# A change to a kernel

A Trainium2 kernel in raw Bass. Each change is traced through the code before it is run; then its result is given, and at the end why.

## The inputs

From the reference program:

~~~python
kernel_name = 'mk_adaln_d1_jaxref_r4_1bcd97'
_drawn_inputs = setup_inputs
def setup_inputs(seed: int=0):
    np.random.seed(seed)
    _w = jnp.asarray
    def _L0_attn_setup():
        import jax, jax.numpy as jnp
        import numpy as np
        B, T, K, H = (2, 512, 256, 16)
        key = jax.random.key(seed)
        ks = jax.random.split(key, 9)
        sc = 0.02
        return {'x': jax.random.normal(ks[0], (B, T, K), dtype=jnp.float32), 'Wq_w': jax.random.normal(ks[1], (K, K), dtype=jnp.float32) * sc, 'Wq_b': jax.random.normal(ks[2], (K,), dtype=jnp.float32) * sc, 'Wk_w': jax.random.normal(ks[3], (K, K), dtype=jnp.float32) * sc, 'Wk_b': jax.random.normal(ks[4], (K,), dtype=jnp.float32) * sc, 'Wv_w': jax.random.normal(ks[5], (K, K), dtype=jnp.float32) * sc, 'Wv_b': jax.random.normal(ks[6], (K,), dtype=jnp.float32) * sc, 'Wo_w': jax.random.normal(ks[7], (K, K), dtype=jnp.float32) * sc, 'Wo_b': jax.random.normal(ks[8], (K,), dtype=jnp.float32) * sc}
    _L0_attn_in = _L0_attn_setup()
    def _L0_ffn_setup():
        import jax, jax.numpy as jnp
        import numpy as np
        E = 8
        K = 2
        D = 256
        B, N = (4, 1024)
        DC = 128
        key = jax.random.key(seed)
        ks = jax.random.split(key, 6)
        x = jax.random.normal(ks[0], (B, N, D), jnp.float32)
        cond = jax.random.normal(ks[1], (B, N, DC), jnp.float32)
        mask = jnp.ones((B, N), jnp.float32)
        W_shared = jax.random.normal(ks[2], (D, D), jnp.float32) * 0.02
        W_expert = jax.random.normal(ks[3], (D, D), jnp.float32) * 0.02
        W_gate = jax.random.normal(ks[4], (D, E - 1), jnp.float32) * 0.02
        bias = jnp.zeros((D,), jnp.float32)
        return dict(x=x, cond=cond, mask=mask, W_shared=W_shared, W_expert=W_expert, W_gate=W_gate, bias=bias)
    _L0_ffn_in = _L0_ffn_setup()
    _L0_c = _w((lambda *s: np.random.randn(*s).astype(np.float32) * 0.05)(4, 256))
    _L0_wmod = _w((lambda *s: np.random.randn(*s).astype(np.float32) * 0.05)(256, 6 * 256) * 256 ** (-0.5))
    _d = {'L0_attn_x': _L0_attn_in['x'], 'L0_attn_Wq_w': _L0_attn_in['Wq_w'], 'L0_attn_Wq_b': _L0_attn_in['Wq_b'], 'L0_attn_Wk_w': _L0_attn_in['Wk_w'], 'L0_attn_Wk_b': _L0_attn_in['Wk_b'], 'L0_attn_Wv_w': _L0_attn_in['Wv_w'], 'L0_attn_Wv_b': _L0_attn_in['Wv_b'], 'L0_attn_Wo_w': _L0_attn_in['Wo_w'], 'L0_attn_Wo_b': _L0_attn_in['Wo_b'], 'L0_ffn_cond': _L0_ffn_in['cond'], 'L0_ffn_mask': _L0_ffn_in['mask'], 'L0_ffn_W_shared': _L0_ffn_in['W_shared'], 'L0_ffn_W_expert': _L0_ffn_in['W_expert'], 'L0_ffn_W_gate': _L0_ffn_in['W_gate'], 'L0_ffn_bias': _L0_ffn_in['bias'], 'L0_c': _L0_c, 'L0_wmod': _L0_wmod}
    _x0 = _d['L0_attn_x']
    _d['L0_attn_x'] = jax.random.normal(jax.random.fold_in(jax.random.key(seed), 1), (4, 1024, 256), dtype=_x0.dtype)
    del _x0
    return _d
def setup_inputs(seed=0):
    import zlib
    import numpy as np
    out = dict(_drawn_inputs(seed))
    spreads = {'L0_ffn_bias': (0.0, 0.31)}
    factors = {'L0_attn_Wq_w': 8.0,
     'L0_attn_Wq_b': 8.0,
     'L0_attn_Wk_w': 8.0,
     'L0_attn_Wk_b': 8.0,
     'L0_attn_Wv_w': 8.0,
     'L0_attn_Wv_b': 8.0,
     'L0_attn_Wo_w': 8.0,
     'L0_attn_Wo_b': 8.0,
     'L0_ffn_W_gate': 8.0}
    for name, (base, spread) in spreads.items():
        noise = np.random.default_rng([zlib.crc32(name.encode()), seed]).standard_normal(out[name].shape)
        drawn = base * np.exp(spread * noise) if base else spread * noise
        out[name] = jnp.asarray(drawn.astype(out[name].dtype))
    for name, factor in factors.items():
        out[name] = (out[name] * factor).astype(out[name].dtype)
    return out
~~~

## The kernel

This version passes the check below. Parts that the changes do not touch are left out, as marked.

~~~python
from contextlib import ExitStack
import concourse.bass as bass
from concourse import mybir
from concourse.alu_op_type import AluOpType as ALU
ACT = mybir.ActivationFunctionType
AX = mybir.AxisListType
F32 = mybir.dt.float32
BF16 = mybir.dt.bfloat16
P = 128
B, T, D = 4, 1024, 256
H, DH = 16, 16
NB = T // P
KT = D // P
CH = 512
NC = T // CH
HG = 4
NG = H // HG
E_GATE = 7
LN_EPS = 1e-5
GATE_FLOOR = 0.25
SCORE_SCALE = 1.0 / D ** 0.5
MASKED = -3.0e38
Q_PARTS = (0, 0, 1, 1, 0, 2)
K_PARTS = (0, 1, 0, 1, 2, 0)
ROWS = DH * len(Q_PARTS)
MROWS = 3
MOD_SA, MOD_CA, MOD_GA, MOD_SB, MOD_CB, MOD_GB = range(6)
def max_tiles():
    tiles = []
    for i in range(NB):
        for half in range(2):
            keys = min((i + 1) * P - half * CH, CH)
            if keys <= 0:
                continue
            heads = max(n for n in (1, 2, 4) if n * keys <= CH)
            for h in range(0, HG, heads):
                tiles.append((i, half, h, heads, half * CH, keys))
    return tiles
def units():
    out = []
    for c in range(NC):
        for j in range((c + 1) * CH // P):
            first = max(c * CH, j * P)
            out.append((c, j, first, (c + 1) * CH - first, j * P >= c * CH))
    return out
MAX_TILES = max_tiles()
UNITS = units()
NMT, NU = len(MAX_TILES), len(UNITS)
NEXP = 2 * NU
NDIAG = sum(u[4] for u in UNITS)
NP_BUF = 3
CHUNK_END = [sum(u[0] <= c for u in UNITS) for c in range(NC)]
NSU = NG * NU
ON_ACT = ("on", "h", "qk", "bc")
def tiles_of_batch():
    at = [(n if n < 2 else 2 * n, ("v", n)) for n in range(NB // 2)]
    for t in range(NG):
        for c in range(NC):
            if (t, c) != (NG - 1, NC - 1):
                at.append((NU * t + CHUNK_END[c] + 2, ("turn", t, c)))
    at += [(WINDOWS[t][1], ("m", t)) for t in range(1, NG)]
    return at
def tiles_of_last():
    at = [(0, ("turn", NG - 1, NC - 1))]
    at += [(1 + i, ("on", i)) for i in range(NB)]
    at += [(2 + i, ("wo", i)) for i in range(NB)]
    at += [(12 + i // 2, ("h", 1, i)) for i in range(4)]
    at += [(14, ("gate",))]
    at += [(18 + i // 2, ("ffn", i)) for i in range(NB)]
    return at
def tiles_of_next():
    at = [(22 + i // 2, ("h", 0, i)) for i in range(4)]
    at += [(24 + n + 4 * (n // 4), ("qk", n)) for n in range(8)]
    at += [(WINDOWS[0][1], ("m", 0))]
    return at
def local_of_last():
    at = [(10, ("aggregate", 1))] + [(11, ("normalise", 1, i)) for i in range(2)]
    at += [(13 + i // 2, ("bias", 1, i)) for i in range(NB)]
    at += [(15, ("gate_soft",)), (16, ("gate_top", 0)), (16, ("gate_top", 1)), (17, ("gate_top", 2)),
           (17, ("gate_top", 3))]
    return at
def local_of_next():
    at = [(12 + i // 2, ("stats", i)) for i in range(NB)]
    at += [(18, ("aggregate", 0))] + [(20 + i, ("normalise", 0, i)) for i in range(2)]
    at += [(25 + n + 4 * (n // 4), ("rest", n)) for n in range(8)]
    at += [(26 + n + 4 * (n // 4), ("second_part", n)) for n in range(8)]
    return at
WINDOWS = {1: (0, 9), 2: (9, 20), 3: (20, 32), 0: (34, NSU - 3)}
def max_tiles_by_unit(last):
    by_unit = [[] for _ in range(NSU)]
    for t, (u0, u1) in WINDOWS.items():
        if t == 0 and last:
            continue
        cost = [x[3] * x[5] for x in MAX_TILES]
        widths = [UNITS[u % NU][3] for u in range(u0, u1)]
        done = k = 0
        for u in range(u0, u1):
            share = sum(cost) * sum(widths[:u + 1 - u0]) / sum(widths)
            while k < NMT and done < share - 1e-9:
                done += cost[k]
                by_unit[u].append(("score", t, k))
                k += 1
        assert k == NMT
    return by_unit
def merged(*lists):
    placed = [((k + 0.5) / len(x), n, item) for n, x in enumerate(lists) for k, item in enumerate(x)]
    return [(at, item) for at, n, item in sorted(placed, key=lambda y: y[:2])]
def step_plan(kind):
    tiles = tiles_of_batch()
    local = [(38 + i // 2, ("scale", i)) for i in range(4)] + [(40 + i, ("bias", 0, i)) for i in range(NB)]
    if kind != "first":
        tiles += tiles_of_last()
        local += local_of_last()
    if kind != "last":
        tiles += tiles_of_next()
        local += local_of_next()
    scores = max_tiles_by_unit(kind == "last")
    plan = []
    for u in range(NSU):
        beside = merged(*([x for at, x in sorted(of, key=lambda y: y[0]) if at == u] for of in (tiles, local)),
                        scores[u])
        own = [(0, ("attend", u // NU, u % NU, 0)), (0.35, ("attend", u // NU, u % NU, 1))]
        if u:
            own.append((0.7, ("weigh", (u - 1) // NU, (u - 1) % NU)))
        plan += [x for at, x in sorted(own + beside, key=lambda y: y[0])]
        plan += [("split_max", t) for t, w in WINDOWS.items() if ("score", t, NMT - 1) in scores[u]]
    plan.append(("weigh", NG - 1, NU - 1))
    return plan
def start_plan():
    plan = [("stats", i) for i in range(NB)] + [("aggregate", 0), ("normalise", 0, 0), ("normalise", 0, 1)]
    plan += [("h", 0, i) for i in range(4)] + [("modulation",)]
    for n in range(10):
        plan += [("qk", n)] if n < 8 else []
        plan += [("second_part", n - 2)] if n >= 2 else []
        plan += [("rest", n - 1)] if 1 <= n <= 8 else []
    for k in range(NMT):
        plan += [("score", 0, k)] + [("bc", k // 6 - 1)] * (k % 6 == 0 and 1 <= k // 6 <= B)
    return plan + [("split_max", 0), ("m", 0)]
def end_plan():
    plan = [("turn", NG - 1, NC - 1)]
    for i in range(NB + 1):
        plan += [("on", i)] if i < NB else []
        plan += [("wo", i - 1)] if i else []
    plan += [("aggregate", 1), ("normalise", 1, 0), ("normalise", 1, 1)] + [("bias", 1, i) for i in range(NB)]
    plan += [("h", 1, i) for i in range(4)]
    return plan + [("gate",), ("gate_soft",)] + [("gate_top", i) for i in range(4)] + [("ffn", i) for i in range(NB)]
TILE_KINDS = ("v", "turn", "on", "wo", "h", "gate", "ffn", "qk", "m", "bc", "score")
class Tiles:
    def __init__(self, plan):
        self.order = [x for x in plan if x[0] in TILE_KINDS]
        self.index = {x: n for n, x in enumerate(self.order)}
        self.all, self.act = len(self.order), sum(x[0] in ON_ACT for x in self.order)
        self.dve = self.all - self.act
    def taken(self, tile):
        upto = self.order[:self.index[tile] + 1]
        on_act = tile[0] in ON_ACT
        return on_act, sum((x[0] in ON_ACT) == on_act for x in upto)
START, END = start_plan(), end_plan()
STEPS = {kind: step_plan(kind) for kind in ("first", "middle", "last")}
TILES = {"start": Tiles(START), "end": Tiles(END), **{k: Tiles(p) for k, p in STEPS.items()}}
def counts_before(kind, b):
    start, first, middle, last = (TILES[k] for k in ("start", "first", "middle", "last"))
    def count(what):
        n = {"start": 0, "first": what(start)}
        n["middle"] = (b - 1) * what(middle) + what(start) + what(first)
        n["last"] = (B - 2) * what(middle) + what(start) + what(first)
        n["end"] = n["last"] + what(last)
        return n[kind]
    if kind != "middle":
        b = 1
    return count(lambda t: t.all), count(lambda t: t.act), count(lambda t: t.dve)
def adaln_block(nc, x, wq_t, wk_t, wv_t, wo_t, ws_t, we_t, wgate, bq, bk, bv, bo, bf, c_t, wmod, out):
    with ExitStack() as ctx:
        def sb(name, shape, dt=F32):
            return ctx.enter_context(nc.sbuf_tensor(name, shape, dt))
        def pb(name, shape, dt=F32):
            return ctx.enter_context(nc.psum_tensor(name, shape, dt))
        def sem(name):
            return ctx.enter_context(nc.semaphore(name))
        counted = []
        def counted_sem(name):
            counted.append(sem(name))
            return counted[-1]
        def after(n):
            return n + 1
# ... lines 186 to 210 left out
        ht = sb("ht", [P, KT, T])
# ... lines 212 to 215 left out
        stage = sb("stage", [P, 2, CH])
        rest = sb("rest", [P, 2, CH])
        parts = sb("parts", [P, 2, 3, T], BF16)
        wm = parts[:, :, :, :].rearrange("p w r n -> p (w r n)").bitcast(F32).rearrange("p (k n) -> p k n", k=KT)
        v = sb("v", [P, NB, H, DH + 1])
        qs = [sb(f"qs{t}", [ROWS + MROWS, HG, T], BF16) for t in range(NG)]
        ks = [sb(f"ks{t}", [ROWS + MROWS, HG, T], BF16) for t in range(NG)]
        mpart = sb("mpart", [P, HG, NB, 2])
        mx = sb("mx", [P, HG * NB])
        mrest = sb("mrest", [P, HG * NB])
        m3 = sb("m3", [P, MROWS, HG * NB], BF16)
        mrow = sb("mrow", [MROWS * HG * NB, P], BF16)
        probs = [sb(f"probs{i}", [P, HG, CH]) for i in range(NP_BUF)]
        gsign, gabs = probs[0][0:B, 0, :], probs[0][0:B, 1, :]
        ot = sb("ot", [P, 2, CH])
        rec = sb("rec", [P, NC, CH // P, HG])
        on = sb("on", [P, NB, H, DH])
        ont = sb("ont", [P, 2, KT, P])
        x1 = sb("x1", [P, NB, D])
# ... lines 235 to 248 left out
        scratch = nc.dram_tensor("parts_scratch", [B, 2, 3, D, T], BF16, kind="Internal").ap()
# ... lines 250 to 264 left out
        tile_act = counted_sem("tile_act")
# ... lines 266 to 274 left out
        parts_stored = [counted_sem(f"parts_stored{i}") for i in range(KT)]
        stack_loaded = [counted_sem(f"stack_loaded{t}") for t in range(NG)]
        mrow_loaded = [counted_sem(f"mrow_loaded{t}") for t in range(NG)]
        v_ready = counted_sem("v_ready")
        m_step = counted_sem("m_step")
# ... lines 280 to 292 left out
        N_WLOADS = 12
        G_STEPS = 6 + NB + 4
        xv = x.rearrange("b (n p) d -> b p n d", p=P)
        ov = out.rearrange("b (n p) d -> b p n d", p=P)
        def apart(engine):
            engine.nop(nofuse=True)
        def tile_wait(engine, kind, b, tile):
            engine.wait_ge(tile_mm, after(counts_before(kind, b)[0] + TILES[kind].index[tile] + 1))
        def bank_of(kind, tile):
            n = TILES[kind].index[tile]
            return work[n % 4] if kind in ("start", "end") else ps_x[n % 3][:, :]
        def score_group(b, t):
            return NG * (b + 1) if t == 0 else NG * b + t
        def steps(engine, part):
            part("start", 0)
            part("first", 0)
            with engine.Fori(1, B - 1) as b:
                part("middle", b)
            part("last", B - 1)
            part("end", B)
        def plan_of(kind):
            return {"start": START, "end": END}.get(kind) or STEPS[kind]
        block = ctx.enter_context(nc.Block())
        @block.sync
        def _(sp):
            def at_batch(b):
                return bass.ds(b, 1)
            def load_x(b, dst, loaded):
                sp.dma_start(dst[:, :, :], xv[at_batch(b)].rearrange("o p n d -> (o p) n d")).then_inc(loaded, 16)
            def store_parts(b, mt):
                for which in range(2):
                    sp.wait_ge(p3_ready, after(8 * b + 4 * mt + 2 * which + 2))
                    for part in range(3):
                        sp.dma_start(scratch[at_batch(b), which, part, mt * P:(mt + 1) * P, :]
                                     .rearrange("o p n -> (o p) n"),
                                     parts[:, which, part, :]).then_inc(parts_stored[mt], 16)
            def load_stacks(b, t, later):
                sp.wait_ge(parts_stored[t // 2], after(96 * b + 96))
                if later:
                    apart(sp)
                    sp.wait_ge(st_mm, after(NEXP * (NG * (b - 1) + t + 1)))
                f0 = t * HG * DH
                for which, dst, order in ((0, qs, Q_PARTS), (1, ks, K_PARTS)):
                    for r, part in enumerate(order):
                        src = scratch[at_batch(b), which, part, f0:f0 + HG * DH, :]
                        sp.dma_start(dst[t][r * DH:(r + 1) * DH, :, :],
                                     src.rearrange("o (h d) n -> (o d) h n", d=DH)
                                     ).then_inc(stack_loaded[t], 16)
            def taken(kind, b, tile):
                sp.wait_ge(tile_dve, after(counts_before(kind, b)[2] + TILES[kind].taken(tile)[1]))
            def load_rows(kind, b, batch, t):
                taken(kind, b, ("m", t))
                n = HG * NB
                for r in range(MROWS):
                    sp.dma_start(qs[t][ROWS + r:ROWS + r + 1, :, :].rearrange("o h (i q) -> o (h i) q", q=P),
                                 mrow[r * n:(r + 1) * n, :]).then_inc(mrow_loaded[t], 16)
            def store_out(kind, b, batch, half):
                n0 = half * NB // 2
                taken(kind, b, ("ffn", n0 + NB // 2 - 1))
                sp.dma_start(ov[at_batch(batch), :, n0:n0 + NB // 2, :].rearrange("o p n d -> (o p) n d"),
                             x1[:, n0:n0 + NB // 2, :]).then_inc(out_stored, 16)
            def part(kind, b):
                if kind == "start":
# ... lines 356 to 361 left out
                    return
                if kind == "end":
                    store_out("end", B, B - 1, 0)
                    store_out("end", B, B - 1, 1)
                    return
                last, this, next_ = b - 1, b, b + 1
# ... lines 368 to 411 left out
        def _(pool):
# ... lines 413 to 429 left out
            def scale_weights(kind, b, piece):
                ga = gate_bc[:, bass.ds(b, 1), 0, :]
                gb = gate_bc[:, bass.ds(b, 1), 1, :]
                if piece == 0:
                    if kind == "first":
                        pool.wait_ge(w_loaded, 16 * N_WLOADS)
                        pool.wait_ge(tile_act, after(TILES["start"].taken(("bc", B - 1))[1]))
                    else:
                        pool.wait_ge(tile_dve, after(counts_before(kind, b)[2] + TILES[kind].taken(("ffn", NB - 1))[1]))
                        pool.wait_ge(x1b_ready, after(NB * b))
                        apart(pool)
# ... lines 441 to 451 left out
            def rstd_of(s, b):
                pool.wait_ge(ln_mv[s], after(NB * b + NB))
                apart(pool)
                pool.tensor_scalar(ve[:, :], mv[:, :, 1], LN_EPS, None, ALU.add).then_inc(ln_rstd[s], 1)
                pool.wait_ge(ln_rstd[s], after(2 * b + 1))
                pool.tensor_tensor(rstd[:, :], ve[:, :], nhalf[:, :], ALU.pow).then_inc(ln_rstd[s], 1)
            def add_bias(b, which, i):
                if which == 0 and i == 0:
                    pool.wait_ge(x1_loaded, after(16 * b + 16))
                    pool.wait_ge(gbias_ready, after(2 * b + 2))
                elif which == 1 and i == 0:
                    pool.wait_ge(xn_ready[1], after(NB * b + NB))
                pool.tensor_tensor(x1[:, i, :], x1[:, i, :], gbias[:, which, :],
                                   ALU.add).then_inc(x1b_ready if which else x1_biased, 1)
            def rest_of(kind, step, b, n):
                mt, which, c = n // 4, n // 2 % 2, n % 2
                pool.wait_ge(p1_ready, after(8 * b + n + 1))
                pool.wait_ge(tile_act, after(counts_before(kind, step)[1] + TILES[kind].taken(("qk", n))[1]))
                pool.wait_ge(p3_ready, after(8 * b + max(n - 1, 0)))
                pool.tensor_tensor(rest[:, n % 2, :], stage[:, n % 2, :],
                                   parts[:, which, 0, c * CH:(c + 1) * CH], ALU.subtract).then_inc(r_ready, 1)
            def third_part(b, n):
                mt, which, c = n // 4, n // 2 % 2, n % 2
                pool.wait_ge(p2_ready, after(8 * b + n + 1))
                pool.tensor_tensor(parts[:, which, 2, c * CH:(c + 1) * CH], rest[:, n % 2, :],
                                   parts[:, which, 1, c * CH:(c + 1) * CH], ALU.subtract).then_inc(p3_ready, 1)
            def mask_diagonal(b, t, u):
                pool.wait_ge(exp_done, after(NEXP * (NG * b + t) + 2 * u + 2))
                pr = probs[u % NP_BUF][:, :, 0:P]
                apart(pool)
                pool.affine_select(out=pr, in_=pr, compare_op=ALU.is_ge, fill=0.0, base=0,
                                   pattern=[[0, HG], [1, P]], channel_multiplier=-1).then_inc(diag_done, 1)
            def part(kind, b):
                nxt = 0 if kind == "start" else b + 1
                for what, *arg in plan_of(kind):
# ... lines 487 to 493 left out
                    elif what == "bias":
                        which, i = arg
                        add_bias(b - 1 if which else b, which, i)
                    elif what == "rest":
                        rest_of(kind, b, nxt, *arg)
                    elif what == "second_part":
                        third_part(nxt, *arg)
            consts()
# ... lines 502 to 504 left out
        def _(act):
            def modulate(kind, b, batch, s, i):
                shift, scale = (MOD_SB, MOD_CB) if s else (MOD_SA, MOD_CA)
                k, ch = i // 2, i % 2
                tile_wait(act, kind, b, ("h", s, i))
                apart(act)
                act.activation(ht[:, k, ch * CH:(ch + 1) * CH], bank_of(kind, ("h", s, i)), ACT.Identity,
                               bias=modc[:, shift, k, bass.ds(batch, 1)],
                               scale=modc[:, scale, k, bass.ds(batch, 1)]).then_inc(tile_act, 1)
            def stage_qk(kind, b, batch, n):
# ... lines 515 to 519 left out
                elif n == 0:
                    act.wait_ge(w_loaded, 16 * N_WLOADS)
                tile_wait(act, kind, b, ("qk", n))
                bank = bank_of(kind, ("qk", n))
                act.activation(parts[:, which, 0, c * CH:(c + 1) * CH], bank, ACT.Identity,
                               bias=bqk[:, which, mt:mt + 1]).then_inc(p1_ready, 1)
# ... lines 526 to 528 left out
            def chunk_out(b, t, c):
                act.wait_ge(pv_done, after(NU * (NG * b + t) + CHUNK_END[c]))
                act.activation(ot[:, c, :], ps_o[:, :], ACT.Copy).then_inc(po_evac, 1)
            def exps(kind, b, t, u, pr):
                width = UNITS[u][3]
                if pr == 0 and not (kind == "first" and NU * t + u < NP_BUF):
                    act.wait_ge(pv_done, after(NSU * b + NU * t + u - NP_BUF + 1))
                act.wait_ge(st_mm, after(NEXP * (NG * b + t) + 2 * u + pr + 1))
                act.activation(probs[u % NP_BUF][:, 2 * pr:2 * pr + 2, 0:width], ps_t[pr][:, :, 0:width],
                               ACT.Exp, scale=SCORE_SCALE).then_inc(exp_done, 1)
            def part(kind, b):
                nxt = 0 if kind == "start" else b + 1
                for what, *arg in plan_of(kind):
# ... lines 542 to 552 left out
                    elif what == "h":
# ... lines 554 to 556 left out
                        modulate(kind, b, b - 1 if s else nxt, s, i)
                    elif what == "qk":
                        stage_qk(kind, b, nxt, *arg)
                    elif what == "on":
                        i, = arg
                        tile_wait(act, kind, b, ("on", i))
                        act.activation(ont[:, i % 2, :, :],
                                       bank_of(kind, ("on", i))[:, 0:D].rearrange("p (k n) -> p k n", k=KT),
                                       ACT.Copy).then_inc(tile_act, 1)
                    elif what == "gate_soft":
                        act.wait_ge(g_step, after(G_STEPS * (b - 1) + 3))
                        act.activation(lexp[:, :, :], lexp[:, :, :], ACT.Exp).then_inc(g_exp, 1)
# ... lines 569 to 572 left out
        def _(dve):
            def spread(a, n):
                return a[:, :].rearrange("p (i o) -> p i o", o=1).to_broadcast([P, NB, n])
            def statistics(s, src, i):
                dve.bn_stats(stats[:, i, :], src[:, i, :]).then_inc(ln_stats[s], 1)
            def aggregate(s, batch):
                for i in range(NB):
                    dve.wait_ge(ln_stats[s], after(NB * batch + i + 1))
                    apart(dve)
                    dve.bn_aggr(mv[:, i, :], stats[:, i, :]).then_inc(ln_mv[s], 1)
            def normalise(kind, b, s, half, batch, src):
                dve.wait_ge(ln_rstd[s], after(2 * batch + 2))
                before = counts_before(kind, b)[0]
                if kind in ("middle", "last") and s == 0:
                    before = before + TILES[kind].index[("h", 1, 3)] + 1
                if kind != "start":
                    dve.wait_ge(tile_mm, after(before))
                for i in range(half * NB // 2, (half + 1) * NB // 2):
                    dve.tensor_scalar(xn[:, i, :], src[:, i, :], mv[:, i, 0:1], rstd[:, i:i + 1],
                                      ALU.subtract, ALU.mult).then_inc(xn_ready[s], 1)
            def second_part(batch, n):
                mt, which, c = n // 4, n // 2 % 2, n % 2
                dve.wait_ge(r_ready, after(8 * batch + n + 1))
                dve.tensor_copy(parts[:, which, 1, c * CH:(c + 1) * CH],
                                rest[:, n % 2, :]).then_inc(p2_ready, 1)
            def values(kind, b, n):
                tile_wait(dve, kind, b, ("v", n))
                for i in range(2):
                    ins = dve.tensor_tensor(v[:, 2 * n + i, :, 0:DH],
                                            bank_of(kind, ("v", n))[:, i * D:(i + 1) * D]
                                            .rearrange("p (h d) -> p h d", d=DH),
                                            bv_bc[:, :].rearrange("p (h d) -> p h d", d=DH), ALU.add)
                ins.then_inc(tile_dve, 1)
            def maximum(kind, b, t, k):
                i, half, h0, heads, key0, keys = MAX_TILES[k]
                tile_wait(dve, kind, b, ("score", t, k))
                dve.tensor_reduce(mpart[:, h0:h0 + heads, i, half],
                                  bank_of(kind, ("score", t, k))[:, 0:heads * keys]
                                  .rearrange("p (h n) -> p h n", h=heads),
                                  AX.X, ALU.max).then_inc(tile_dve, 1)
            def split_maxima(kind, b, t):
                g = score_group(-1 if kind == "start" else b, t)
                dve.wait_ge(tile_dve, after(counts_before(kind, b)[2] + TILES[kind].taken(("score", t, NMT - 1))[1]))
                dve.tensor_reduce(mx[:, :], mpart[:, :, :, :].rearrange("p h i a -> p (h i) a"),
                                  AX.X, ALU.max).then_inc(m_step, 1)
# ... lines 618 to 626 left out
            def maxima_rows(kind, b, t):
                tile_wait(dve, kind, b, ("m", t))
                if kind != "start":
                    dve.wait_ge(mrow_loaded[(t - 1) % NG], after(48 * b + 48))
                bank = bank_of(kind, ("m", t))[:, 0:P // 2].bitcast(BF16)
                dve.tensor_copy(mrow[:, :], bank[0:MROWS * HG * NB, :]).then_inc(tile_dve, 1)
            def turn(kind, b, batch, t, c):
                tile_wait(dve, kind, b, ("turn", t, c))
                bank = bank_of(kind, ("turn", t, c))
                dve.reciprocal(rec[:, c, :, :].rearrange("p k h -> p (k h)"),
                               bank.rearrange("p (n r) -> p n r", r=2 * DH)[:, :, DH]).then_inc(rec_ready, 1)
                dve.wait_ge(rec_ready, after(NC * (NG * batch + t) + c + 1))
                k = CH // P
                for j in range(k):
                    ins = dve.tensor_tensor(on[:, k * c + j, HG * t:HG * t + HG, :],
                                            bank[:, j * P:(j + 1) * P].rearrange("p (h r) -> p h r", h=HG)[:, :, 0:DH],
                                            rec[:, c, j, :].rearrange("p (h o) -> p h o", o=1).to_broadcast([P, HG, DH]),
                                            ALU.mult)
                ins.then_inc(tile_dve, 1)
            def output(kind, b, batch, i):
                tile_wait(dve, kind, b, ("wo", i))
                if i == 0:
                    dve.wait_ge(x1_biased, after(NB * batch + NB))
                dve.tensor_tensor(x1[:, i, :], bank_of(kind, ("wo", i))[:, 0:D], x1[:, i, :],
                                  ALU.add).then_inc(tile_dve, 1)
                dve.wait_ge(tile_dve, after(counts_before(kind, b)[2] + TILES[kind].taken(("wo", i))[1]))
                statistics(1, x1, i)
            def linker(batch, done):
                step = [done]
                def link(ins):
                    step[0] += 1
                    ins.then_inc(g_step, 1)
                    dve.wait_ge(g_step, after(G_STEPS * batch + step[0]))
                return link
            def take_logits(kind, b):
                tile_wait(dve, kind, b, ("gate",))
                dve.tensor_copy(logit[:, :, 0:E_GATE],
                                bank_of(kind, ("gate",))[:, 0:8 * NB]
                                .rearrange("p (i e) -> p i e", e=8)[:, :, 0:E_GATE]).then_inc(tile_dve, 1)
            def gate_softmax(kind, b, batch):
                link = linker(batch, 0)
                dve.wait_ge(tile_dve, after(counts_before(kind, b)[2] + TILES[kind].taken(("gate",))[1]))
                link(dve.tensor_reduce(lmax[:, :], logit[:, :, :], AX.X, ALU.max))
                dve.tensor_tensor(lexp[:, :, :], logit[:, :, :], spread(lmax, 8), ALU.subtract).then_inc(g_step, 2)
            def gate_top(batch, piece):
                link = linker(batch, (3, 6, 6 + NB // 2, 6 + NB)[piece])
                if piece == 0:
# ... lines 674 to 688 left out
            def finish(kind, b, batch, i):
                if i == 0:
                    dve.wait_ge(x1b_ready, after(NB * batch + NB))
                tile_wait(dve, kind, b, ("ffn", i))
                bank = bank_of(kind, ("ffn", i))
                dve.scalar_tensor_tensor(out=y[:, i % 2, :], in0=bank[:, D:2 * D], scalar=wsum[:, i:i + 1],
                                         in1=x1[:, i, :], op0=ALU.mult, op1=ALU.add).then_inc(y_ready, 1)
                dve.wait_ge(y_ready, after(NB * batch + i + 1))
                dve.tensor_tensor(x1[:, i, :], bank[:, 0:D], y[:, i % 2, :], ALU.add).then_inc(tile_dve, 1)
            def silu_of_c():
                dve.wait_ge(c_exp, 1)
                dve.tensor_scalar(ect[:, :, :], ect[:, :, :], 1.0, None, ALU.add).then_inc(silu_step, 1)
                dve.wait_ge(silu_step, 1)
                dve.reciprocal(ect[:, :, :], ect[:, :, :]).then_inc(silu_step, 1)
                dve.wait_ge(silu_step, 2)
                dve.tensor_tensor(silu[:, :, :], ct[:, :, :], ect[:, :, :], ALU.mult).then_inc(silu_step, 1)
# ... lines 705 to 713 left out
                dve.wait_ge(mod_step, 4)
                dve.tensor_scalar(gsign, grow[:, :], 0.0, 2.0, ALU.is_ge, ALU.mult).then_inc(mod_step, 1)
                dve.scalar_tensor_tensor(out=gabs, in0=grow[:, :], scalar=-1.0, in1=grow[:, :],
                                         op0=ALU.mult, op1=ALU.max).then_inc(mod_step, 1)
                dve.wait_ge(mod_step, 6)
                dve.tensor_scalar(gabs, gabs, GATE_FLOOR, None, ALU.max).then_inc(mod_step, 1)
                dve.wait_ge(mod_step, 7)
                dve.scalar_tensor_tensor(out=grow[:, :], in0=gsign, scalar=-1.0, in1=gabs,
                                         op0=ALU.add, op1=ALU.mult).then_inc(gate_ready, 1)
                dve.memset(ps_o[:, :], 0.0).then_inc(gate_ready, 1)
                dve.wait_ge(w_loaded, 16 * N_WLOADS)
            def part(kind, b):
                nxt = 0 if kind == "start" else b + 1
                last = b - 1
                for what, *arg in plan_of(kind):
                    if what == "score":
                        maximum(kind, b, *arg)
                    elif what == "split_max":
                        split_maxima(kind, b, *arg)
                    elif what == "m":
                        maxima_rows(kind, b, *arg)
                    elif what == "modulation":
                        modulation()
                    elif what == "v":
                        values(kind, b, *arg)
                    elif what == "turn":
                        turn(kind, b, last if tuple(arg) == (NG - 1, NC - 1) else b, *arg)
                    elif what == "wo":
                        output(kind, b, last, *arg)
                    elif what == "aggregate":
                        aggregate(arg[0], last if arg[0] else nxt)
                    elif what == "normalise":
                        s, half = arg
                        normalise(kind, b, s, half, last if s else nxt, x1 if s else xs)
                    elif what == "stats":
                        i, = arg
                        if i == 0:
                            dve.wait_ge(x_loaded, after(16 * nxt + 16))
                        statistics(0, xs, i)
                    elif what == "gate":
                        take_logits(kind, b)
                    elif what == "gate_soft":
                        gate_softmax(kind, b, last)
                    elif what == "gate_top":
                        gate_top(last, *arg)
                    elif what == "ffn":
                        finish(kind, b, last, *arg)
                    elif what == "second_part":
                        second_part(nxt, *arg)
            dve.memset(v[:, :, :, DH:DH + 1], 1.0).then_inc(dve_const, 1)
            dve.memset(mpart[:, :, :, :], MASKED).then_inc(dve_const, 1)
            dve.memset(logit[:, :, :], MASKED).then_inc(dve_const, 1)
            for t in (0, 1):
                dve.memset(ks[t][ROWS:ROWS + MROWS, :, :], 1.0).then_inc(dve_const, 1)
            dve.wait_ge(dve_const, 5)
            silu_of_c()
            steps(dve, part)
        @block.tensor
        def _(pe):
            def claim(kind, b, tile):
                tiles = TILES[kind]
                banks = 4 if kind in ("start", "end") else 3
                n = tiles.index[tile]
                before = counts_before(kind, b)
                if n >= banks:
                    taken(kind, b, tiles.order[n - banks])
                elif n == 0 and kind not in ("start", "end"):
                    pe.wait_ge(tile_act, after(before[1]))
                    pe.wait_ge(tile_dve, after(before[2]))
                return bank_of(kind, tile)
            def taken(kind, b, tile):
                on_act, count = TILES[kind].taken(tile)
                before = counts_before(kind, b)
                pe.wait_ge(tile_act if on_act else tile_dve, after(before[1 if on_act else 2] + count))
            def values(kind, b, n):
                bank = claim(kind, b, ("v", n))
                for i in range(2):
                    blk = 2 * n + i
                    for k in range(KT):
                        mm = pe.matmul(bank[:, i * D:(i + 1) * D], ht[:, k, blk * P:(blk + 1) * P],
                                       wv[:, k, :], start=(k == 0), stop=(k == KT - 1))
                mm.then_inc(tile_mm, 1)
            def turn(kind, b, batch, t, c):
                bank = claim(kind, b, ("turn", t, c))
                pe.wait_ge(po_evac, after(NC * (NG * batch + t) + c + 1))
                for j in range(CH // P):
                    mm = pe.transpose(bank[:, j * P:(j + 1) * P], ot[:, c, j * P:(j + 1) * P], ident[:, :])
                mm.then_inc(tile_mm, 1)
            def features(kind, b, i):
                bank = claim(kind, b, ("on", i))
                if kind == "end":
                    taken(kind, b, ("turn", NG - 1, NC - 1))
                for k in range(KT):
                    mm = pe.transpose(bank[:, k * P:(k + 1) * P],
                                      on[:, i, 8 * k:8 * k + 8, :].rearrange("p h d -> p (h d)"), ident[:, :])
                mm.then_inc(tile_mm, 1)
            def project_out(kind, b, batch, i):
                bank = claim(kind, b, ("wo", i))
                if kind == "end":
                    taken(kind, b, ("on", i))
                if i == 0:
                    pe.wait_ge(w_scaled, after(6 * batch + 6))
                for k in range(KT):
                    mm = pe.matmul(bank[:, 0:D], ont[:, i % 2, k, :], wo_g[:, k, :],
                                   start=(k == 0), stop=(k == KT - 1))
                mm.then_inc(tile_mm, 1)
            def transpose_h(kind, b, s, batch, i):
                bank = claim(kind, b, ("h", s, i))
                k, ch = i // 2, i % 2
                pe.wait_ge(xn_ready[s], after(NB * batch + 4 * ch + 4))
                for q in range(4):
                    mm = pe.transpose(bank[:, q * P:(q + 1) * P], xn[:, 4 * ch + q, k * P:(k + 1) * P], ident[:, :])
                mm.then_inc(tile_mm, 1)
            def gate_logits(kind, b):
                bank = claim(kind, b, ("gate",))
                if kind == "end":
                    taken(kind, b, ("h", 1, 3))
                for i in range(NB):
                    for k in range(KT):
                        mm = pe.matmul(bank[:, 8 * i:8 * i + E_GATE], ht[:, k, i * P:(i + 1) * P], wg[:, k, :],
                                       start=(k == 0), stop=(k == KT - 1))
                mm.then_inc(tile_mm, 1)
            def ffn(kind, b, i):
                bank = claim(kind, b, ("ffn", i))
                for k in range(KT):
                    mm = pe.matmul(bank, ht[:, k, i * P:(i + 1) * P], wse_g[:, k, :],
                                   start=(k == 0), stop=(k == KT - 1))
                mm.then_inc(tile_mm, 1)
            def project_qk(kind, b, n):
                mt, which, c = n // 4, n // 2 % 2, n % 2
                bank = claim(kind, b, ("qk", n))
                if kind == "start":
                    taken(kind, b, ("h", 0, 3))
                for k in range(KT):
                    mm = pe.matmul(bank, (wq, wk)[which][:, k, mt * P:(mt + 1) * P],
                                   ht[:, k, c * CH:(c + 1) * CH], start=(k == 0), stop=(k == KT - 1))
                mm.then_inc(tile_mm, 1)
            def scores(kind, b, t, k):
                i, half, h0, heads, key0, keys = MAX_TILES[k]
                if k == 0:
                    batch = 0 if kind == "start" else b + 1 if t == 0 else b
                    pe.wait_ge(stack_loaded[t], after(192 * batch + 192))
                bank = claim(kind, b, ("score", t, k))
                for h in range(heads):
                    hh = h0 + h
                    o = bank[:, h * keys:(h + 1) * keys]
                    diagonal = key0 + keys == (i + 1) * P
                    mm = pe.matmul(o, qs[t][0:ROWS, hh, i * P:(i + 1) * P], ks[t][0:ROWS, hh, key0:key0 + keys],
                                   start=True, stop=not diagonal)
                    if diagonal:
                        mm = pe.matmul(o[:, keys - P:keys], ident_b[:, :], mask_b[:, :], start=False, stop=True)
                mm.then_inc(tile_mm, 1)
            def transpose_maxima(kind, b, t):
                bank = claim(kind, b, ("m", t))[:, 0:P // 2].bitcast(BF16)
                g = score_group(-1 if kind == "start" else b, t)
                pe.wait_ge(m3_ready, after(g + 1))
                pe.transpose(bank[0:MROWS * HG * NB, :], m3[:, :, :].rearrange("p r n -> p (r n)"),
                             ident_b[:, :]).then_inc(tile_mm, 1)
            def scores_t(kind, b, t, u, pr):
                c, j, first, width, diagonal = UNITS[u]
                if u == 0 and pr == 0:
                    pe.wait_ge(mrow_loaded[t], after(48 * b + 48))
                    if kind == "first" and t == 0:
                        taken("start", 0, ("bc", B - 1))
                        pe.wait_ge(pool_const, 11)
                        pe.wait_ge(gate_ready, 2)
                        taken("start", 0, ("m", 0))
                e = NEXP * t + 2 * u + pr
                if not (kind == "first" and e < 2):
                    pe.wait_ge(exp_done, after(NEXP * NG * b + e - 1))
                for h in range(2):
                    hh = 2 * pr + h
                    mm = pe.matmul(ps_t[pr][:, h, 0:width], ks[t][0:ROWS + MROWS, hh, j * P:(j + 1) * P],
                                   qs[t][0:ROWS + MROWS, hh, first:first + width], start=True, stop=True)
                mm.then_inc(st_mm, 1)
            def weigh_values(kind, b, t, u):
                c, j, first, width, diagonal = UNITS[u]
                last = u + 1 == NU or UNITS[u + 1][0] != c
                pe.wait_ge(exp_done, after(NEXP * (NG * b + t) + 2 * u + 2))
                if diagonal:
                    pe.wait_ge(diag_done, after(NDIAG * (NG * b + t) + sum(x[4] for x in UNITS[:u + 1])))
                if t == 0 and j % 2 == 0:
                    taken(kind, b, ("v", j // 2))
                if j == 0:
                    pe.wait_ge(po_evac, after(NC * (NG * b + t) + c))
                for hh in range(HG):
                    mm = pe.matmul(ps_o[32 * hh:32 * hh + DH + 1, CH - width:CH], v[:, j, HG * t + hh, :],
                                   probs[u % NP_BUF][:, hh, 0:width], start=(j == 0), stop=last)
                mm.then_inc(pv_done, 1)
            def modulation():
                pe.wait_ge(wm_loaded, 16)
                pe.wait_ge(silu_step, 3)
                for m in range(6 * KT):
                    for k in range(KT):
                        mm = pe.matmul(ps_x[0][:, m * B:(m + 1) * B], wm[:, k, m * P:(m + 1) * P], silu[:, k, :],
                                       start=(k == 0), stop=(k == KT - 1))
                mm.then_inc(mod_mm, 1)
                for e, m in enumerate((MOD_GA, MOD_GB)):
                    for k in range(KT):
                        mm = pe.matmul(ps_o[0:B, e * D:(e + 1) * D], silu[:, k, :], wm[:, k, m * D:(m + 1) * D],
                                       start=(k == 0), stop=(k == KT - 1))
                mm.then_inc(mod_mm, 1)
                pe.wait_ge(w_loaded, 16 * N_WLOADS)
            def spread_gates(kind, b, batch):
                bank = claim(kind, b, ("bc", batch))
                pe.wait_ge(gate_ready, 1)
                pe.matmul(bank, sel[:, batch, :], grow[:, :], start=True, stop=True).then_inc(tile_mm, 1)
            def part(kind, b):
                nxt = 0 if kind == "start" else b + 1
                last = b - 1
                for what, *arg in plan_of(kind):
                    if what == "modulation":
                        modulation()
                    elif what == "bc":
                        spread_gates(kind, b, *arg)
                    elif what == "attend":
                        scores_t(kind, b, *arg)
                    elif what == "weigh":
                        weigh_values(kind, b, *arg)
                    elif what == "score":
                        scores(kind, b, *arg)
                    elif what == "m":
# ... lines 936 to 938 left out
                    elif what == "turn":
                        turn(kind, b, last if tuple(arg) == (NG - 1, NC - 1) else b, *arg)
                    elif what == "on":
                        features(kind, b, *arg)
                    elif what == "wo":
                        project_out(kind, b, last, *arg)
                    elif what == "h":
                        s, i = arg
                        transpose_h(kind, b, s, last if s else nxt, i)
                    elif what == "gate":
                        gate_logits(kind, b)
                    elif what == "ffn":
                        ffn(kind, b, *arg)
                    elif what == "qk":
                        project_qk(kind, b, *arg)
            pe.wait_ge(pool_const, 9)
            steps(pe, part)
def kernel(L0_attn_x, L0_attn_Wq_w, L0_attn_Wq_b, L0_attn_Wk_w, L0_attn_Wk_b, L0_attn_Wv_w, L0_attn_Wv_b,
# ... lines 957 to 961 left out
    def rows(a):
        return np.ascontiguousarray(a)
    def turned(a):
        return np.ascontiguousarray(np.asarray(a).T)
    def line(a):
        return rows(a).reshape(1, -1)
# ... lines 968 to 976 left out
    args = {n: nc.dram_tensor(n, a.shape, mybir.dt.from_np(a.dtype), kind="ExternalInput").ap()
            for n, a in arrays.items()}
    args["out"] = nc.dram_tensor("out", (B, T, D), F32, kind="ExternalOutput").ap()
# ... lines 980 to 983 left out
~~~

## The check

Each version is built for the chip and then run in the instruction-level simulator with its race detector on. The run must end, and the outputs must be finite and agree with the reference within bounds. A version can fail by a data race, a semaphore race, a deadlock, NaN or inf, wrong values, a read of memory that it has not written, or a refusal by the build. The simulator fills memory that was never written with NaN and refuses most reads of bytes that still belong to an earlier tile.

## Change 1, to the kernel above

~~~diff
--- before.py
+++ after.py
@@ -48,7 +48,7 @@
 NMT, NU = len(MAX_TILES), len(UNITS)
 NEXP = 2 * NU
 NDIAG = sum(u[4] for u in UNITS)
-NP_BUF = 3
+NP_BUF = 2
 CHUNK_END = [sum(u[0] <= c for u in UNITS) for c in range(NC)]
 NSU = NG * NU
 ON_ACT = ("on", "h", "qk", "bc")
@@ -58,32 +58,32 @@
         for c in range(NC):
             if (t, c) != (NG - 1, NC - 1):
                 at.append((NU * t + CHUNK_END[c] + 2, ("turn", t, c)))
-    at += [(WINDOWS[t][1], ("m", t)) for t in range(1, NG)]
+    at += [(WINDOWS[t][1] + 1, ("m", t)) for t in range(1, NG)]
     return at
 def tiles_of_last():
     at = [(0, ("turn", NG - 1, NC - 1))]
     at += [(1 + i, ("on", i)) for i in range(NB)]
     at += [(2 + i, ("wo", i)) for i in range(NB)]
-    at += [(12 + i // 2, ("h", 1, i)) for i in range(4)]
-    at += [(14, ("gate",))]
-    at += [(18 + i // 2, ("ffn", i)) for i in range(NB)]
+    at += [(13 + i // 2, ("h", 1, i)) for i in range(4)]
+    at += [(15, ("gate",))]
+    at += [(19 + i // 2, ("ffn", i)) for i in range(NB)]
     return at
 def tiles_of_next():
-    at = [(22 + i // 2, ("h", 0, i)) for i in range(4)]
-    at += [(24 + n + 4 * (n // 4), ("qk", n)) for n in range(8)]
-    at += [(WINDOWS[0][1], ("m", 0))]
+    at = [(23 + i // 2, ("h", 0, i)) for i in range(4)]
+    at += [(25 + n + 4 * (n // 4), ("qk", n)) for n in range(8)]
+    at += [(WINDOWS[0][1] + 1, ("m", 0))]
     return at
 def local_of_last():
     at = [(10, ("aggregate", 1))] + [(11, ("normalise", 1, i)) for i in range(2)]
     at += [(13 + i // 2, ("bias", 1, i)) for i in range(NB)]
-    at += [(15, ("gate_soft",)), (16, ("gate_top", 0)), (16, ("gate_top", 1)), (17, ("gate_top", 2)),
-           (17, ("gate_top", 3))]
+    at += [(16, ("gate_soft",)), (17, ("gate_top", 0)), (17, ("gate_top", 1)), (18, ("gate_top", 2)),
+           (18, ("gate_top", 3))]
     return at
 def local_of_next():
     at = [(12 + i // 2, ("stats", i)) for i in range(NB)]
     at += [(18, ("aggregate", 0))] + [(20 + i, ("normalise", 0, i)) for i in range(2)]
-    at += [(25 + n + 4 * (n // 4), ("rest", n)) for n in range(8)]
-    at += [(26 + n + 4 * (n // 4), ("second_part", n)) for n in range(8)]
+    at += [(26 + n + 4 * (n // 4), ("rest", n)) for n in range(8)]
+    at += [(27 + n + 4 * (n // 4), ("second_part", n)) for n in range(8)]
     return at
 WINDOWS = {1: (0, 9), 2: (9, 20), 3: (20, 32), 0: (34, NSU - 3)}
 def max_tiles_by_unit(last):
~~~

### Trace

**Step 1. The diff.**
- `NP_BUF = 2`: list `probs` has 2 slots; touches `u % NP_BUF` in `exps`, `mask_diagonal`, `weigh_values`, and the `pv_done` count.
- `("m", t)` for t=1..3 and t=0: one unit later; `ps_x` bank indices, `mrow`, `mrow_loaded`.
- `("h", 1, i)` 12→13, gate 14→15, ffn 18→19: tile order, banks, `ht`, `x1`.
- `("h", 0, i)` 22→23, qk 24→25: tile order, `ht`, `parts`.
- gate_soft and gate_top one unit later; rest and second_part one unit later: `g_step`, `rest`, `p2_ready`, `p3_ready`.

**Step 2. Sizes.** Chunk 0 has j=0..3, chunk 1 has j=0..7, so NU=12, NSU=48, CHUNK_END=[4,12]. Widths per head group in units of 128: 4,3,2,1,4,4,4,4,4,3,2,1, sum 36. MAX_TILES per i: 1,2,4,4,5,6,8,8, so NMT=38; total cost 144 in units of 128.

**Step 3. Two probs slots.** Does `exps` of unit u overwrite a slot still being read? It waits `pv_done` for `NSU*b + NU*t + u - NP_BUF + 1`, that is u-1 at b=0, so weigh(0..u-2) are complete; slot u%2 was last read by weigh(u-2). For u=0,1 of "first" the wait is skipped and no reader exists. For a later batch u=0 waits 48b-1, covering unit 46, the last user of slot 0. The Pool's mask of u-2 precedes weigh(u-2) through `diag_done`. Cycle? PE issues attend(u,0), attend(u,1), weigh(u-1). exps(u) needs weigh(u-2), issued during unit u-1; attend(u,·) needs only exps(u-1), which needs weigh(u-3). No cycle. `gsign, gabs` live in `probs[0]`, and the first `scores_t` waits `gate_ready` 2. An unseen use of `probs[2]` cannot be judged.

**Step 4. The m tiles.** New places: t=1 at 10, t=2 at 21, t=3 at 33, t=0 at 46. Consumers wait `mrow_loaded[t]` at units 12, 24, 36 and at the next batch's unit 0, all later in PE order. `maxima_rows` for t=1 waits `mrow_loaded[0]` ≥ 48b+48, already reached from the earlier load. split_max of the next group comes at unit 19 or later, so `m3` is not rewritten before transpose m1 at 10. SP's order in `part` is left out; the ffn, m and qk items keep their mutual order, so nothing printed shows a cycle.

**Step 5. How PE learns that ACT has written `ht`.** `gate_logits` has an explicit wait only `if kind == "end": taken(kind, b, ("h", 1, 3))`. In a step kind the ordering must come from `claim`: `taken(kind, b, tiles.order[n - banks])` with banks=3. So gate is safe only if it, or a tile before it, sits 3 or more places after `("h", 1, 3)`, or some other wait covers that ACT write. The order around units 13 to 15 therefore matters.

**Step 6. Score tiles there.** Window 2 is (9,20): widths 3,2,1,4,3,2,1,4,4,4,4 sum 32, share 4.5 per width. Cumulative shares: u12 45, u13 58.5, u14 67.5, u15 72. Cumulative tile costs run ...k12 48, k13 52, k14 56, k15 60, k16 64, k17 68, k18 72. Hence u13 gets k13,14,15; u14 gets k16,17; u15 gets k18.

**Step 7. Old order.** Unit 13 had h(1,2), h(1,3) at .25,.75 against scores .167,.5,.833: s13,h12,s14,h13,s15. Unit 14 had turn(0,1) and gate at .25,.75 with scores .25,.75: turn,s16,gate,s17. The sequence h13,s15,turn,s16,gate makes s16 claim the bank of h13, waiting its `tile_act`. Gate was covered.

**Step 8. New order.** Unit 14 holds turn(0,1) (12+2=14), h(1,2), h(1,3) at .167,.5,.833, and s16,s17 at .25,.75: turn,s16,h12,s17,h13. Unit 15 holds gate at .5 and s18 at .5; the tie goes to the lower list number, so gate,s18. The three tiles before gate are h12,s17,h13. Claim waits for `order[n-3]` = `("h", 1, 2)` on `tile_act`. The count is one short of h13's increment.

**Step 9. Does another PE wait cover h13?** Between h13 (unit 14, .833) and gate (unit 15, .5), PE issues attend(15,0) at 0 and attend(15,1) at .35. They wait `exp_done` for `NEXP*NG*b + e - 1`, e=30 and 31, hence the exps of unit 14, pr 0 and pr 1. In ACT's order these stand at 0 and .35 of unit 14, before h13's activation at .833. weigh(14) at .7 comes after gate and waits the same exps. exps(15,0) follows h13 on ACT, but PE first waits for it at attend(16,0). s17's claim waits s16's or older tiles: n-3 is turn, on DVE. h13's own claim waits s16, also on DVE. DVE and Pool never wait on h13's `tile_act` before these points in the printed lines. Nothing orders them.

**Step 10. The bytes.** h(1,3) has k=1, ch=1, so `modulate` writes `ht[:, 1, 512:1024]`. Gate reads `ht[:, k, i*P:(i+1)*P]`; for i=4..7, k=1 that is the same 512 columns. PE reaches the first after nine short matmuls with 7 columns each, while ACT must first see `tile_mm` of h13 and process 512 columns. Race confirmed, in both "middle" and "last", as both hold turn(0,1) and window 2. The Trainium skill describes the engines as independent processors, ordered only by semaphores, so issue order gives no help.

**Step 11. The parallel place, qk after h(0,3).** Window 3 has width 36, share 4: u24 reaches 56 (k11..14), u25 reaches 68 (k15..17). Unit 24: s11,h02,s12,s13,h03,s14; unit 25: s15,qk0,s16. qk0's n-3 is h03, so its claim waits exactly that write. This one holds.

**Step 12. Remaining moves.** wo7 at unit 9 follows s0,s1, which follow on7 and wo6; s1 or an earlier claim reaches on7. ffn at 19..22 is after gate_top at 18 in DVE order and before h(0,·) at 23, whose activation waits `tile_mm` past every ffn. third_part n=3 is near unit 30, ahead of stack 0's use at 34. Parts of stage_qk and gate_top are left out; their shifts are uniform.

**Step 13. Weighing.** Probs reuse closes on the `pv_done` wait. The gate tile's read of `ht` has lost its wait on every schedule of "middle" and "last". A stale value might also show as wrong numbers, but the race detector should meet the unordered pair first. Forecast: a data race between ACT's h(1,3) write and PE's gate read.

Verdict before the run: it fails with a data race (chance of passing: 4 in 100).

### Result

The version failed with a data race.

~~~text
RaceCondition: Single-core race (core 0)
READ(ht) without proper synchronization with prior op WRITE(ht) which is Activation instruction #193, but this READ is only synchronized with Activation instructions through #192.
Prior Instruction I-1967 : ACT Activation out=[dt.float32@ht_set+1536:[[2048, 128], [1, 512]]] in=[dt.float32@ps_x2_set:[[512, 128], [1, 512]], dt.float32@modc_set:R[Activation_tmp_1954][[48, 128], [1, 1]], dt.float32@modc_set:R[Activation_tmp_1960][[48, 128], [1, 1]], 0] func=ActivationFunctionType.Identity  update:S[tile_act]++1
Current Instruction I-7497 :  PE Matmult out=[dt.float32@ps_x0_set+32:[[512, 128], [1, 7]]] in=[dt.float32@wg_set+7:[[14, 128], [1, 7]], dt.float32@ht_set+1536:[[2048, 128], [1, 128]]] start_tensor_calc=False stop_tensor_calc=True tile_size=(128, 128) tile_position=(0, 0) 
~~~

## Trying a fix

Steps 8 to 10 found this fault. Activation #193 is the h(1,3) write at `ht_set+1536`; the current matmul is the gate read for i=4, k=1, output offset 32 in `ps_x0`. Synchronization through #192 is the claim on h(1,2), one `tile_act` increment short.

~~~diff
--- before.py
+++ after.py
@@ -827,6 +827,5 @@
             def gate_logits(kind, b):
                 bank = claim(kind, b, ("gate",))
-                if kind == "end":
-                    taken(kind, b, ("h", 1, 3))
+                taken(kind, b, ("h", 1, 3))
                 for i in range(NB):
                     for k in range(KT):
~~~

Every gate matmul now follows the `tile_act` count of h(1,3) in all kinds, and ffn follows gate. ACT reaches that write after exps of unit 14 and needs no later PE work, so no cycle appears. The qk tiles keep their claim on h(0,3); wo7 is covered because wo6 claims the bank of on7. The remaining risk is a fault in left-out lines, such as the SP order or a use of `probs[2]`. Chance of passing: 90 in 100.

The patched version passed the check.

The run confirms that the `tile_act` wait on h(1,3) removes the race and that no deadlock follows; the patched version was not run on a chip. The patch cures the fault and keeps every move of the change. It gives up letting the gate matmuls for i=0 to 3, which need only columns 0 to 511, overlap h(1,3). The wait could also stand before i=4, or gate could come two tiles later, where its claim would fall on h(1,3); one tile later it would fall on s17, which DVE takes, and the race would remain.

## Why change 1 failed

The deciding rule is the code's own `order[n - banks]` wait: a claim frees a bank and orders data only by accident. The Trainium skill's overview adds that engines run independently and are ordered only by semaphores.

In the passing kernel the order was h(1,3), s15, turn(0,1), s16, gate. The claim of s16 waited for h(1,3) and covered the gate.

On a chip, the gate could thus read stale `ht` and compute wrong gate logits; not run.

The trace in hindsight. The forecast was right. Steps 5 to 10 decided it. The recount agrees: window 2 gives k13 to k15, k16 and k17, then k18 to units 13, 14 and 15, and the `exp_done` waits at unit 15 reach only unit 14's exps.

Step 11 also holds: h(0,3), s14, s15, qk0 puts h(0,3) exactly three places back. Steps 3, 4 and 12 left doubts on lines not printed: other uses of `probs[2]`, the SP order, `stage_qk` and `gate_top`. The failing run stops at the gate read of unit 15, so it does not settle them. The patched version keeps all those moves and passes, so in the simulator they hold. No second fault was named.

To carry over. When a change moves tiles in a rotating-bank plan, recompute for each consumer which producer its `order[n - banks]` claim really waits for, because a data dependency that was covered only by that bank reuse can lose its wait.
